# A change to a kernel

A Trainium2 kernel in Tile for eight cores. Each change is traced through the code before it is run; then its result is given, and at the end why.

## The inputs

From the reference program:

~~~python
kernel_name = 'mk_early_fusion_d1_tok_img1024_r4_38bcdd'
~~~

The reference program's inputs, by name, type and shape, before any split over the cores:

~~~text
x: bfloat16 [64, 3, 84, 84]
txt: bfloat16 [64, 77, 256]
L0_tok_W: bfloat16 [768, 256]
L0_attn_Wq: bfloat16 [256, 256]
L0_attn_Wk: bfloat16 [256, 256]
L0_attn_Wv: bfloat16 [256, 256]
L0_attn_gq: bfloat16 [16]
L0_attn_gk: bfloat16 [16]
L0_attn_Wo: bfloat16 [256, 256]
L0_attn_bo: bfloat16 [256]
L0_attn_ln_w: bfloat16 [256]
L0_attn_ln_b: bfloat16 [256]
L0_ffn_Wg: bfloat16 [256, 8]
L0_ffn_W1: bfloat16 [8, 256, 1024]
L0_ffn_b1: bfloat16 [8, 1024]
L0_ffn_W2: bfloat16 [8, 1024, 256]
L0_ffn_b2: bfloat16 [8, 256]
~~~

## The kernel

This version passes the check below.

~~~python
import concourse.bass as bass
import concourse.tile as tile
from concourse import mybir
BF = mybir.dt.bfloat16
F16 = mybir.dt.float16
F32 = mybir.dt.float32
I32 = mybir.dt.int32
U32 = mybir.dt.uint32
ALU = mybir.AluOpType
ACT = mybir.ActivationFunctionType
AX = mybir.AxisListType
NB, T, NI, NT, D = 8, 102, 25, 77, 256
E, F, CAP = 8, 1024, 3264
GROUPS = [(0, 2), (2, 5), (5, 8)]
EPS = 1e-5
THRESH, SHARP = 0.29514, 15.0
SL = 128
Q = 4
def input_shard_spec():
    m = ("core_a", "core_b", "hbm")
    return {"x": (m, None, None, None), "txt": (m, None, None)}
def kernel(tc, ins, outs):
    nc = tc.nc
    V, S, G, PE, SP = nc.vector, nc.scalar, nc.gpsimd, nc.tensor, nc.sync
    x, txt, out = ins["x"], ins["txt"], outs[0]
    PSUM = bass.MemoryType.PSUM
    from contextlib import ExitStack
    es = ExitStack()
    with es:
        cp = es.enter_context(tc.tile_pool(name="const", bufs=1))
        wk = es.enter_context(tc.tile_pool(name="work", bufs=2))
        psp = es.enter_context(tc.tile_pool(name="psp", bufs=4, space=PSUM))
        BANKS = {"ps": 4, "av": 2, "yp": 1, "lg": 1}
        def ps(name, shape=(128, 512), dt=F32, tag="ps"):
            return psp.tile(list(shape), dt, name=name, tag=tag, bufs=BANKS[tag])
        def after(later, earlier):
            tc.add_manual_dep(later.ins, earlier.ins.name,
                              mybir.DependencyInfo(mybir.DependencyClass.NoSync, mybir.DependencyReason.DATA),
                              reason="accumulation groups share a bank")
        def behind(later, earlier, why):
            tc.add_manual_dep(later.ins, earlier.ins.name,
                              mybir.DependencyInfo(mybir.DependencyClass.Sync, mybir.DependencyReason.DATA), reason=why)
        early = ExitStack()
        pre_p = early.enter_context(tc.tile_pool(name="early", bufs=1))
        xs = pre_p.tile([96, 5, 4, 84], BF, name="xs")
        xq = x[:, :, 0:80, :].rearrange("b c (pi j r) w -> j (b c) pi (r w)", pi=5, j=4)
        for j in range(4):
            (SP if j % 2 == 0 else S).dma_start(out=xs[24 * j:24 * j + 24].rearrange("p pi r w -> p pi (r w)"), in_=xq[j])
        Ht = pre_p.tile([NT, NB, D], BF, name="Ht")
        SP.dma_start(out=Ht[:], in_=txt[:, :, :].rearrange("b t d -> t b d"))
        wraw = {}
        for n in ("Wq", "Wk", "Wv", "Wo"):
            wraw[n] = cp.tile([128, 2, D], BF, name="r" + n)
        sv = cp.tile([128, 128], BF, name="sv")
        V.memset(sv[:], 0.0)
        SP.dma_start(out=sv[0:2, :], in_=ins["L0_attn_ln_w"][:].rearrange("(k p) -> k p", p=128))
        SP.dma_start(out=sv[2:4, :], in_=ins["L0_attn_ln_b"][:].rearrange("(k p) -> k p", p=128))
        ones = cp.tile([128, 128], BF, name="ones")
        G.memset(ones[:], 1.0)
        half = cp.tile([128, 8], F32, name="half")
        V.memset(half[:], -0.5)
        warm = cp.tile([1, 1], F32, name="warm")
        S.activation(warm[:], half[0:1, 0:1], ACT.Gelu)
        ident = cp.tile([128, 128], BF, name="ident")
        G.affine_select(out=ident[:], in_=ones[:], pattern=[[-1, 128]], compare_op=ALU.is_equal, fill=0.0,
                        base=0, channel_multiplier=1)
        for n in ("Wq", "Wk"):
            G.dma_start(out=wraw[n][:], in_=ins["L0_attn_" + n][:, :].rearrange("(k p) d -> p k d", p=128))
        tw = pre_p.tile([128, 6, D], BF, name="tw")
        G.dma_start(out=tw[:], in_=ins["L0_tok_W"][:, :].rearrange("(k p) d -> p k d", p=128))
        H = cp.tile([128, NB, D], F32, name="H")
        bo = cp.tile([128, D], BF, name="bo")
        wg = cp.tile([128, 2, E], BF, name="wg")
        b2 = cp.tile([128, E, D], BF, name="b2")
        W1 = cp.tile([128, E, 2, F], BF, name="W1")
        W2 = cp.tile([128, E, 8, D], BF, name="W2")
        b1r = cp.tile([128, E, 2, 128], BF, name="b1r")
        xp = pre_p.tile([96, 4, 400], BF, name="xp")
        scr = nc.dram_tensor("patch_scr", [600, 256], BF)
        for r in range(4):
            (S.copy if r % 2 == 0 else V.tensor_copy)(
                xp[:, r, :].rearrange("p (pw pi pj) -> p pw pi pj", pi=5, pj=5),
                xs[:, :, r, 0:80].rearrange("p pi (pj pw) -> p pw pi pj", pj=5))
        xst = SP.dma_start(out=scr[:, :].rearrange("r i -> (r i)").rearrange("(q j e) -> j q e", j=4, e=1600),
                           in_=xp[:].rearrange("p r e -> p (r e)"))
        un = pre_p.tile([128, 5, 256], BF, name="un")
        und = SP.dma_start(out=un[:120, :, :], in_=scr[:, :].rearrange("(a p) i -> p a i", p=120))
        upper = cp.tile([128, 128], BF, name="upper")
        hsel = cp.tile([128, 8], BF, name="hsel")
        htmp = cp.tile([128, 8], BF, name="htmp")
        G.affine_select(out=htmp[:], in_=ones[:, :8], pattern=[[-16, 8]], compare_op=ALU.is_ge, fill=0.0,
                        base=0, channel_multiplier=1)
        G.affine_select(out=hsel[:], in_=htmp[:], pattern=[[16, 8]], compare_op=ALU.is_ge, fill=0.0,
                        base=15, channel_multiplier=-1)
        hall = pre_p.tile([32, 4, 128], BF, name="hall")
        hall2 = pre_p.tile([32, 4, 128], BF, name="hall2")
        on4 = ones[:32, :].unsqueeze(1).broadcast_to([32, 4, 128])
        G.affine_select(out=hall[:], in_=on4, pattern=[[128, 4], [1, 128]], compare_op=ALU.is_ge, fill=0.0,
                        base=0, channel_multiplier=-16)
        G.affine_select(out=hall2[:], in_=hall[:], pattern=[[-128, 4], [-1, 128]], compare_op=ALU.is_ge, fill=0.0,
                        base=15, channel_multiplier=16)
        pk = pre_p.tile([32, 2, 16], F32, name="pk")
        G.affine_select(out=pk[:], in_=ones[:32, :32].rearrange("p (j k) -> p j k", j=2), pattern=[[-1, 2], [-2, 16]],
                        compare_op=ALU.is_equal, fill=0.0, base=0, channel_multiplier=1)
        vps = ps("vps", (128, 1024), BF)
        PE.transpose(vps[:, :4], sv[:4, :], ident[:4, :4])
        vT = cp.tile([128, 4], F32, name="vT")
        S.copy(vT[:], vps[:, :4])
        lnb = cp.tile([128, 2], BF, name="lnb")
        S.copy(lnb[:], vps[:, 2:4])
        wqk = cp.tile([128, 2, 2, D], BF, name="wqk")
        for i, n in enumerate(("Wq", "Wk")):
            for k in range(2):
                S.activation(wqk[:, k, i, :], wraw[n][:, k, :], ACT.Copy, scale=vT[:, k:k + 1])
        bps = ps("bps")
        for i, n in enumerate(("Wq", "Wk")):
            for m in range(2):
                for k in range(2):
                    mi = PE.matmul(bps[:, 2 * i + m:2 * i + m + 1], lhsT=wraw[n][:, k, 128 * m:128 * m + 128],
                                   rhs=lnb[:, k:k + 1], start=k == 0, stop=k == 1)
                    if i + m > 0 and k == 0:
                        after(mi, last)
                    last = mi
        bqk = cp.tile([128, 4], F32, name="bqk")
        S.copy(bqk[:], bps[:, :4])
        gv2 = cp.tile([2, 128], BF, name="gv2")
        G.dma_start(out=gv2[0:1, :], in_=ins["L0_attn_gq"][:].unsqueeze(0).unsqueeze(0).broadcast_to([1, 8, 16]))
        G.dma_start(out=gv2[1:2, :], in_=ins["L0_attn_gk"][:].unsqueeze(0).unsqueeze(0).broadcast_to([1, 8, 16]))
        cb = cp.tile([128, 1], F32, name="cb")
        G.memset(cb[:], -0.5 * SHARP * THRESH)
        G.affine_select(out=upper[:], in_=ones[:], pattern=[[1, 128]], compare_op=ALU.is_gt, fill=0.0,
                        base=0, channel_multiplier=-1)
        iof = cp.tile([128, 128], F32, name="iof")
        G.iota(iof[:], pattern=[[1, 128]], base=0, channel_multiplier=0, allow_small_or_imprecise_dtypes=True)
        ioe = cp.tile([128, E], F32, name="ioe")
        G.iota(ioe[:], pattern=[[SL, E]], base=0, channel_multiplier=0, allow_small_or_imprecise_dtypes=True)
        io16 = cp.tile([128, 128], F16, name="io16")
        G.tensor_scalar(io16[:], iof[:], -1000.0, 1.0, op0=ALU.add, op1=ALU.mult)
        onf = pre_p.tile([128, T], F32, name="onf")
        G.memset(onf[:], 1.0)
        shf = pre_p.tile([128, T], F32, name="shf")
        G.affine_select(out=shf[:], in_=onf[:], pattern=[[-1, T]], compare_op=ALU.is_equal, fill=0.0,
                        base=NI, channel_multiplier=1)
        shi = pre_p.tile([128, 4, NI], F32, name="shi")
        G.affine_select(out=shi[:], in_=onf[:, :NI].unsqueeze(1).broadcast_to([128, 4, NI]), pattern=[[-32, 4], [-1, NI]],
                        compare_op=ALU.is_equal, fill=0.0, base=0, channel_multiplier=1)
        trif = cp.tile([128, 8, 8], F32, name="trif")
        G.affine_select(out=trif[:], in_=onf[:, :64].rearrange("p (a b) -> p a b", a=8), pattern=[[1, 8], [-1, 8]],
                        compare_op=ALU.is_gt, fill=0.0, base=0, channel_multiplier=0)
        bsel = cp.tile([128, 4, SL], BF, name="bsel")
        G.affine_select(out=bsel[:], in_=ones[:].unsqueeze(1).broadcast_to([128, 4, SL]), pattern=[[-1, 4], [0, SL]],
                        compare_op=ALU.is_equal, fill=0.0, base=0, channel_multiplier=1)
        row0 = cp.tile([128, 128], BF, name="row0")
        G.affine_select(out=row0[:], in_=ones[:], pattern=[[0, 128]], compare_op=ALU.is_equal, fill=0.0,
                        base=0, channel_multiplier=1)
        RW = 3 * T + 128
        ress = [cp.tile([128, RW], F16, name=f"res{j}") for j in range(8)]
        for t_ in ress:
            G.memset(t_[:, 4 * T:], 0.0)
        for b_ in (b2, b1r):
            G.memset(b_[:], 0.0)
        for n in ("Wv", "Wo"):
            S.dma_start(out=wraw[n][:], in_=ins["L0_attn_" + n][:, :].rearrange("(k p) d -> p k d", p=128))
        hl = G.dma_start(out=H[NI:T, :, :], in_=txt[:, :, :].rearrange("b t d -> t b d"))
        rest = [hl,
                SP.dma_start(out=bo[:], in_=ins["L0_attn_bo"][:].unsqueeze(0).broadcast_to([128, D])),
                SP.dma_start(out=wg[:], in_=ins["L0_ffn_Wg"][:, :].rearrange("(k p) e -> p k e", p=128)),
                SP.dma_start(out=b2[0:1], in_=ins["L0_ffn_b2"][:, :].unsqueeze(0)),
                SP.dma_start(out=b1r[0:4], in_=ins["L0_ffn_b1"][:, :].rearrange("e (a f p) -> f e a p", a=2, p=128))]
        for w_ in rest:
            behind(w_, xst, "loads needed later queue behind the patches")
        for e in range(E):
            for w_ in (SP.dma_start(out=W1[:, e, :, :], in_=ins["L0_ffn_W1"][e].rearrange("(k p) f -> p k f", p=128)),
                       SP.dma_start(out=W2[:, e, :, :], in_=ins["L0_ffn_W2"][e].rearrange("(f p) d -> p f d", p=128))):
                behind(w_, und, "expert weights load behind the patches")
        def rsqrt(xv, rows, n, tag):
            y = wk.tile([128, n], F32, name="rs_y", tag=tag + "y")
            t = wk.tile([128, n], F32, name="rs_t", tag=tag + "t")
            ti = wk.tile([128, n], I32, name="rs_i", tag=tag + "i")
            r = slice(0, rows)
            V.tensor_scalar(ti[r], xv.bitcast(I32), 1, None, op0=ALU.logical_shift_right)
            V.tensor_scalar(y[r].bitcast(I32), ti[r], -1, 0x5F3759DF, op0=ALU.mult, op1=ALU.add)
            for _ in range(2):
                V.tensor_tensor(t[r], y[r], y[r], op=ALU.mult)
                V.scalar_tensor_tensor(t[r], t[r], -0.5, xv, op0=ALU.mult, op1=ALU.mult)
                V.scalar_tensor_tensor(y[r], t[r], 1.5, y[r], op0=ALU.add, op1=ALU.mult)
            return y
        def lnln(mv, rows, nb, tag, eng=V):
            ab = wk.tile([128, 2, nb], F32, name="ab", tag=tag + "ab")
            r = slice(0, rows)
            V.tensor_scalar(ab[r, 0, :], mv[r, :, 1], EPS, None, op0=ALU.add)
            V.tensor_scalar(ab[r, 1, :], mv[r, :, 1], 1.0 + EPS, EPS * EPS, op0=ALU.mult, op1=ALU.add)
            if eng is G:
                y = wk.tile([128, 2 * nb], F32, name="rs", tag=tag + "rs")
                G.tensor_tensor(y[r], ab[r].rearrange("p a b -> p (a b)"), half[r, :2 * nb], op=ALU.pow)
            else:
                y = rsqrt(ab[r].rearrange("p a b -> p (a b)"), rows, 2 * nb, tag)
            sc = wk.tile([128, nb], F32, name="sc", tag=tag + "sc")
            V.scalar_tensor_tensor(sc[r], ab[r, 1, :], 0.5, y[r, 0:nb], op0=ALU.mult, op1=ALU.mult)
            V.tensor_tensor(sc[r], sc[r], y[r, nb:2 * nb], op=ALU.mult)
            return y, sc
        x1T = cp.tile([128, 2, NB, T], BF, name="x1T")
        qp = cp.tile([128, 2, 2, NB, T], BF, name="qp")
        kk = cp.tile([128, 2, NB, T], BF, name="kk")
        def qkproj(w, cols, nb, half, t0, rawt, sqt, tag):
            for c in range(4):
                i, m = c // 2, c % 2
                pt = ps("qk")
                for k in range(2):
                    PE.matmul(pt[:, :cols], lhsT=wqk[:, k, i, 128 * m:128 * m + 128], rhs=x1T[:, k, half:half + nb, t0:t0 + w],
                              start=k == 0, stop=k == 1)
                S.activation(rawt[:, c, :], pt[:, :cols], ACT.Identity, bias=bqk[:, c:c + 1])
                V.tensor_tensor(sqt[:, c, :], rawt[:, c, :], rawt[:, c, :], op=ALU.mult)
        def invnorm(ss, rows, n, tag):
            y = pre_p.tile([128, n], F32, name="in_y", tag=tag + "y")
            t = pre_p.tile([128, n], F32, name="in_t", tag=tag + "t")
            ti = pre_p.tile([128, n], I32, name="in_i", tag=tag + "i")
            rn = pre_p.tile([128, n], BF, name="rn", tag=tag + "rn")
            r = slice(0, rows)
            V.tensor_scalar(ti[r], ss.bitcast(I32), 1, None, op0=ALU.logical_shift_right)
            V.tensor_scalar(y[r].bitcast(I32), ti[r], -1, 0x5F1FFFF9, op0=ALU.mult, op1=ALU.add)
            V.tensor_tensor(t[r], y[r], ss, op=ALU.mult)
            V.tensor_tensor(t[r], t[r], y[r], op=ALU.mult)
            V.scalar_tensor_tensor(t[r], t[r], -2.38924456, y[r], op0=ALU.add, op1=ALU.mult)
            V.tensor_scalar(rn[r], t[r], -0.703952253, 1e12, op0=ALU.mult, op1=ALU.min)
            return rn
        rawt, rnt, ssts, scts = [], [], [], []
        stt_ = wk.tile([128, NB, 6], F32, name="stt_", tag="stt_")
        mvt = wk.tile([128, NB, 2], F32, name="mvt", tag="mvt")
        sct_ = cp.tile([128, NB], F32, name="sct_")
        def text_ln(q):
            for b in range(Q * q, Q * q + Q):
                V.bn_stats(stt_[:NT, b, :], Ht[:, b, :])
            for b in range(Q * q, Q * q + Q):
                V.bn_aggr(mvt[:NT, b, :], stt_[:NT, b, :])
            rt, sc = lnln(mvt[:, Q * q:Q * q + Q, :], NT, Q, f"lt{q}", V if q == 0 else G)
            V.tensor_copy(sct_[:NT, Q * q:Q * q + Q], sc[:NT, :])
            tp = ps("x1p", (128, 2, Q, 128), BF)
            for bb in range(Q):
                b = Q * q + bb
                x1 = wk.tile([128, D], BF, name="x1", tag="x1", bufs=4)
                V.tensor_scalar(x1[:NT], Ht[:, b, :], mvt[:NT, b, 0:1], rt[:NT, Q + bb:Q + bb + 1], op0=ALU.subtract, op1=ALU.mult)
                for m in range(2):
                    PE.transpose(tp[:, m, bb, :NT], x1[:NT, 128 * m:128 * m + 128], ident[:NT, :NT])
            for m in range(2):
                (S.copy if m == 0 else V.tensor_copy)(x1T[:, m, Q * q:Q * q + Q, NI:T], tp[:, m, :, :NT])
        def text_qk(q):
            raw = pre_p.tile([128, 4, Q * NT], BF, name=f"raw{q}")
            sq = pre_p.tile([128, 4, Q * NT], BF, name="sq", tag=f"sq{q}")
            rawt.append(raw)
            qkproj(NT, Q * NT, Q, Q * q, NI, raw, sq, f"t{q}")
            sst = ps("sst", tag="lg" if q == 0 else "yp")
            for bb in range(Q):
                for c in range(4):
                    o0 = 32 * bb + 8 * c
                    PE.matmul(sst[:NT, o0:o0 + 8], lhsT=sq[:, c, NT * bb:NT * bb + NT], rhs=hsel[:], start=True, stop=True)
            rnt.append(invnorm(sst[:NT, :128], NT, 128, f"it{q}"))
        def text_norm(q):
            tp = ps("rnp", (128, Q, 256), BF)[:32]
            for bb in range(Q):
                PE.transpose(tp[:, bb, :NT], rnt[q][:NT, 32 * bb:32 * bb + 32], ident[:NT, :NT])
            rnT = wk.tile([32, Q, NT], BF, name="rnT", tag="rnT")
            S.copy(rnT[:], tp[:, :, :NT])
            for v in range(6):
                c = v // 2 if v < 4 else v - 2
                rb = ps("rb")
                PE.matmul(rb[:, :Q * NT], lhsT=hrow[:, v, :], rhs=rnT[:].rearrange("h b t -> h (b t)"), start=True, stop=True)
                o = (qp[:, v // 2, v % 2, :, :] if v < 4 else kk[:, v - 4, :, :])[:, Q * q:Q * q + Q, NI:T]
                if v >= 4:
                    rs_ = wk.tile([128, Q * NT], BF, name="rs_", tag="rs_")
                    S.copy(rs_[:], rb[:, :Q * NT])
                    rb = rs_
                (V if v < 4 else G).tensor_tensor(o, rb[:, :Q * NT].rearrange("p (b t) -> p b t", b=Q),
                                rawt[q][:, c, :].rearrange("p (b t) -> p b t", b=Q), op=ALU.mult)
        text_ln(0)
        text_qk(0)
        par = pre_p.tile([32, 2], F32, name="par")
        V.reduce_sum(par[:], pk[:], axis=AX.X)
        hrow = cp.tile([32, 6, 128], BF, name="hrow")
        for v in range(6):
            if v < 4:
                V.tensor_scalar(hrow[:, v, :], hall2[:, v // 2, :], par[:, v % 2:v % 2 + 1], None, op0=ALU.mult)
            else:
                V.tensor_copy(hrow[:, v, :], hall2[:, v - 2, :])
        gps = ps("gps", (128, 1024), BF)
        PE.transpose(gps[:, :2], gv2[:, :], ident[:2, :2])
        gT = cp.tile([128, 2], F32, name="gT")
        V.tensor_copy(gT[:], gps[:, :2])
        gsel = cp.tile([128, 2, 2, 32], BF, name="gsel")
        V.memset(gsel[:], 0.0)
        for i in range(2):
            for m in range(2):
                V.tensor_scalar(gsel[:, i, m, 16 * i + 8 * m:16 * i + 8 * m + 8], hsel[:], gT[:, i:i + 1], None, op0=ALU.mult)
        unT = pre_p.tile([128, 2, NB, 96], BF, name="unT")
        V.memset(unT[:, :, :, 75:96], 0.0)
        for hf in range(2):
            tp = ps("ups", (128, 1024), BF)
            for a in range(5):
                PE.transpose(tp[:, 120 * a:120 * a + 120], un[:120, a, 128 * hf:128 * hf + 128], ident[:120, :120])
            (V.tensor_copy if hf == 0 else S.copy)(unT[:, hf, :, :75], tp[:, :600].rearrange("p (b u) -> p b u", b=NB))
        sti = wk.tile([128, 2, 6], F32, name="sti", tag="sti")
        mvi = wk.tile([128, 2, 2], F32, name="mvi", tag="mvi")
        emb = []
        for q in range(2):
            ep_ = ps("emb", tag="av")
            emb.append(ep_)
            n = 0
            for j in range(3):
                for hf in range(2):
                    for bb in range(Q):
                        PE.matmul(ep_[32 * bb:32 * bb + 32, :D], lhsT=unT[:, hf, Q * q + bb, j:96:3], rhs=tw[:, 2 * j + hf, :],
                                  start=n == 0, stop=n == 5)
                    n += 1
            V.bn_stats(sti[:, q, :], ep_[:, :D])
            V.bn_aggr(mvi[:, q, :], sti[:, q, :])
        ri, sci = lnln(mvi, 128, 2, "li", G)
        for q in range(2):
            x1 = wk.tile([128, D], BF, name="x1i", tag="x1i")
            V.tensor_scalar(x1[:], emb[q][:, :D], mvi[:, q, 0:1], ri[:, 2 + q:3 + q], op0=ALU.subtract, op1=ALU.mult)
            tp = ps("x1ip", (128, 1024), BF, tag="lg" if q == 0 else "yp")
            for m in range(2):
                PE.transpose(tp[:, 128 * m:128 * m + 128], x1[:, 128 * m:128 * m + 128], ident[:])
            (V.tensor_copy if q == 0 else S.copy)(
                x1T[:, :, Q * q:Q * q + Q, 0:NI], tp[:, :256].rearrange("p (m b t) -> p m b t", m=2, b=Q)[:, :, :, :NI])
        text_norm(0)
        rawi = pre_p.tile([128, 4, NB * NI], BF, name="rawi")
        sqi = pre_p.tile([128, 4, NB * NI], BF, name="sqi")
        qkproj(NI, NB * NI, NB, 0, 0, rawi, sqi, "i")
        ssi = ps("ssi", tag="lg")
        for q in range(2):
            for c in range(4):
                PE.matmul(ssi[:100, 32 * q + 8 * c:32 * q + 8 * c + 8], lhsT=sqi[:, c, 100 * q:100 * q + 100], rhs=hsel[:],
                          start=True, stop=True)
        rni = invnorm(ssi[:100, :64], 100, 64, "ii")
        tp = ps("rnpi", (128, 1024), BF, tag="yp")
        for q in range(2):
            PE.transpose(tp[:32, 100 * q:100 * q + 100], rni[:100, 32 * q:32 * q + 32], ident[:100, :100])
        rnTi = wk.tile([32, 200], BF, name="rnTi", tag="rnTi")
        S.copy(rnTi[:], tp[:32, :200])
        for v in (0, 1, 4, 2, 3, 5):
            c = v // 2 if v < 4 else v - 2
            rb = ps("rbi")
            PE.matmul(rb[:, :NB * NI], lhsT=hrow[:, v, :], rhs=rnTi[:], start=True, stop=True)
            o = (qp[:, v // 2, v % 2, :, :] if v < 4 else kk[:, v - 4, :, :])[:, :, 0:NI]
            V.tensor_tensor(o, rb[:, :NB * NI].rearrange("p (b t) -> p b t", b=NB),
                            rawi[:, c, :].rearrange("p (b t) -> p b t", b=NB), op=ALU.mult)
        sc2 = cp.tile([128, NB, 2], F32, name="sc2")
        G.memset(sc2[:, :, 0], 1.0)
        def v_scale(q):
            sps = ps("sps", tag="yp")
            PE.matmul(sps[:T, 0:Q], lhsT=shf[:NT, :], rhs=sct_[:NT, Q * q:Q * q + Q], start=True, stop=False, skip_group_check=True)
            for bb in range(Q):
                PE.matmul(sps[:NI, bb:bb + 1], lhsT=shi[:, bb, :], rhs=sci[:, q:q + 1],
                          start=False, stop=bb == Q - 1, skip_group_check=True)
            V.tensor_copy(sc2[:T, Q * q:Q * q + Q, 1], sps[:T, :Q])
        v_scale(0)
        for q in range(2):
            for bb in range(Q):
                (V.tensor_copy if bb % 2 == 0 else S.copy)(H[0:NI, Q * q + bb, :], emb[q][32 * bb:32 * bb + NI, :D])
        for b in range(NB):
            G.tensor_tensor(H[:T, b, :], H[:T, b, :], bo[:T, :], op=ALU.add)
        GR = [{"gi": gi, "b0": b0, "nb": b1 - b0} for gi, (b0, b1) in enumerate(GROUPS)]
        state = {}
        cnt = cp.tile([128, 17], F32, name="cnt")
        V.memset(cnt[:], 0.0)
        top = cp.tile([1, 8], F32, name="top")
        V.memset(top[:], 0.0)
        mv2 = cp.tile([128, NB, 2], F32, name="mv2")
        def stage2(b):
            gt = wk.tile([128, 2, 16], F32, name="gt", tag="gt", bufs=3)
            gv = wk.tile([128, D], BF, name="gv", tag="gv", bufs=3)
            vp = ps("vp")
            for k in range(2):
                last = PE.matmul(vp[:T, :D], lhsT=x1T[:, k, b, :], rhs=wraw["Wv"][:, k, :], start=k == 0, stop=k == 1)
            n = 0
            for v in range(6):
                i, m = (0, v // 2) if v < 4 else (1, v - 4)
                mi = PE.matmul(vp[:T, 256:288], lhsT=qp[:, m, v % 2, b, :] if i == 0 else kk[:, m, b, :], rhs=gsel[:, i, m, :],
                               start=v == 0, stop=v == 5)
                if v == 0:
                    after(mi, last)
            V.tensor_tensor(gt[:T], vp[:T, 256:288].rearrange("p (a h) -> p a h", a=2),
                            sc2[:T, b, :].unsqueeze(2).broadcast_to([T, 2, 16]), op=ALU.mult)
            V.tensor_tensor(gv[:T].rearrange("p (h d) -> p h d", d=16), vp[:T, :D].rearrange("p (h d) -> p h d", d=16),
                            gt[:T, 1, :].unsqueeze(2).broadcast_to([T, 16, 16]), op=ALU.mult)
            yield
            for j in range(4):
                sp = ps("sp")
                for m in range(2):
                    PE.matmul(sp[:T, 2 * T * m:2 * T * m + 2 * T], lhsT=kk[32 * j:32 * j + 32, m, b, :],
                              rhs=qp[32 * j:32 * j + 32, m, :, b, :], start=True, stop=True)
                res = ress[4 * (b % 2) + j]
                S.activation(res[:T, :4 * T], sp[:T, :4 * T], ACT.Tanh, bias=cb[:T, 0:1], scale=0.5 * SHARP)
                if j % 2 == 1:
                    yield
            av = ps("av", tag="av")
            PE.matmul(av[:, :D], lhsT=ones[:T, :], rhs=gv[:T, :], start=True, stop=False, skip_group_check=True)
            for j in range(4):
                res = ress[4 * (b % 2) + j]
                for s4 in range(4):
                    h = 8 * (s4 // 2) + 2 * j + s4 % 2
                    mi = PE.matmul(av[:, 16 * h:16 * h + 16], lhsT=res[:T, T * s4:T * s4 + 128], rhs=gv[:T, 16 * h:16 * h + 16],
                                   start=False, stop=(j == 3 and s4 == 3), skip_group_check=True)
            coll = wk.tile([128, D], BF, name="coll", tag="coll")
            V.tensor_tensor(coll[:T].rearrange("p (h d) -> p h d", d=16), av[:T, :D].rearrange("p (h d) -> p h d", d=16),
                            gt[:T, 0, :].unsqueeze(2).broadcast_to([T, 16, 16]), op=ALU.mult)
            yield
            tp = ps("cp", (128, 1024), BF)
            for m in range(2):
                PE.transpose(tp[:, 128 * m:128 * m + T], coll[:T, 128 * m:128 * m + 128], ident[:T, :T])
            cT = wk.tile([128, 2, T], BF, name="cT", tag="cT")
            V.tensor_copy(cT[:], tp[:, :256].rearrange("p (m t) -> p m t", m=2)[:, :, :T])
            yield
            for k in range(2):
                PE.matmul(av[:T, 256:512], lhsT=cT[:, k, :], rhs=wraw["Wo"][:, k, :], start=k == 0, stop=k == 1)
            V.tensor_tensor(H[:T, b, :], H[:T, b, :], av[:T, 256:512], op=ALU.add)
            st2 = wk.tile([128, 6], F32, name="st2", tag="st2")
            V.bn_stats(st2[:T, :], H[:T, b, :])
            V.bn_aggr(mv2[:T, b, :], st2[:T, :])
        acc = cp.tile([128, 24], BF, name="acc")
        V.memset(acc[:], 0.0)
        for gd in GR:
            gd["x2"] = cp.tile([128, gd["nb"], D], BF, name=f"x2_{gd['gi']}")
            G.memset(gd["x2"][96:128], 0.0)
            gd["pm"] = cp.tile([128, gd["nb"], 8], F32, name=f"pm_{gd['gi']}")
            G.memset(gd["pm"][96:128], 0.0)
            gd["n"] = cp.tile([1, 12], I32, name=f"n32_{gd['gi']}")
            for j, c_ in enumerate((1, SL, 4, 2)):
                G.memset(gd["n"][:, 8 + j:9 + j], c_)
        def stage3(gd):
            gi, b0, nb, x2, pm, n32 = (gd[n] for n in ("gi", "b0", "nb", "x2", "pm", "n"))
            a2 = wk.tile([128, nb], F32, name="a2", tag="a2")
            V.tensor_scalar(a2[:T], mv2[:T, b0:b0 + nb, 1], EPS, None, op0=ALU.add)
            r2 = wk.tile([128, nb], F32, name="r2", tag="r2")
            G.tensor_tensor(r2[:T], a2[:T], half[:T, :nb], op=ALU.pow)
            nm = wk.tile([128, nb], F32, name="nm", tag="nm")
            V.scalar_tensor_tensor(nm[:T], mv2[:T, b0:b0 + nb, 0], -1.0, r2[:T], op0=ALU.mult, op1=ALU.mult)
            lgp = ps("lgp", tag="lg")
            x2T = wk.tile([128, nb, 2, T], BF, name="x2T", tag="x2T", bufs=1)
            for i in range(nb):
                if i % 2 == 0:
                    S.activation(x2[:T, i, :], H[:T, b0 + i, :], ACT.Identity, bias=nm[:T, i:i + 1], scale=r2[:T, i:i + 1])
                else:
                    V.tensor_scalar(x2[:T, i, :], H[:T, b0 + i, :], mv2[:T, b0 + i, 0:1], r2[:T, i:i + 1],
                                    op0=ALU.subtract, op1=ALU.mult)
            yield
            tp = ps("x2p", (128, nb, 2, 128), BF)
            for i in range(nb):
                for m in range(2):
                    PE.transpose(tp[:, i, m, :T], x2[:T, i, 128 * m:128 * m + 128], ident[:T, :T])
            V.tensor_copy(x2T[:], tp[:, :, :, :T])
            yield
            last = None
            for i in range(nb):
                for k in range(2):
                    mi = PE.matmul(lgp[:T, 8 * i:8 * i + 8], lhsT=x2T[:, i, k, :], rhs=wg[:, k, :], start=k == 0, stop=k == 1)
                    if last is not None and k == 0:
                        after(mi, last)
                    last = mi
            lg = wk.tile([128, nb, 8], F32, name="lg", tag="lg")
            S.copy(lg[:T].rearrange("p b e -> p (b e)"), lgp[:T, :8 * nb])
            mx = wk.tile([128, nb, 8], F32, name="mx", tag="mx")
            ix = wk.tile([128, nb, 8], U32, name="ix", tag="ix")
            for i in range(nb):
                V.max(mx[:T, i, :], lgp[:T, 8 * i:8 * i + 8])
            for i in range(nb):
                V.max_index(ix[:T, i, :], mx[:T, i, :], lg[:T, i, :])
            mk = cp.tile([128, nb, 24], BF, name=f"mk_{gi}")
            gd["mk"] = mk
            V.tensor_tensor(mk[:T, :, 0:16].rearrange("p b (k e) -> p b k e", k=2),
                            iof[:T, 0:8].unsqueeze(1).unsqueeze(1).broadcast_to([T, nb, 2, 8]),
                            ix[:T, :, 0:2].unsqueeze(3).broadcast_to([T, nb, 2, 8]), op=ALU.is_equal)
            V.tensor_tensor(mk[:T, :, 16:24], mk[:T, :, 0:8], mk[:T, :, 8:16], op=ALU.add)
            yield
            pp = lgp[:T, 32:32 + 24 * nb].rearrange("p (b e) -> p b e", e=24)
            mi = PE.matmul(pp, lhsT=upper[:T, :T], rhs=mk[:T], start=True, stop=False, skip_group_check=True)
            after(mi, last)
            for sh in range(1, nb):
                PE.matmul(pp[:, sh:nb, :], lhsT=ones[:T, :T], rhs=mk[:T, 0:nb - sh, :], start=False, stop=False, skip_group_check=True)
            last = PE.matmul(pp, lhsT=ones[:T, :T], rhs=acc[:T, :].unsqueeze(1).broadcast_to([T, nb, 24]),
                             start=False, stop=True, skip_group_check=True)
            for i in range(nb):
                mi = PE.matmul(lgp[0:1, 128:136], lhsT=ones[:T, 0:1], rhs=mk[:T, i, 16:24], start=i == 0, stop=i == nb - 1)
                if i == 0:
                    after(mi, last)
            V.tensor_scalar(n32[:, 0:8], lgp[0:1, 128:136], 1.0, float(SL), op0=ALU.max, op1=ALU.min)
            V.tensor_tensor(top[:], top[:], lgp[0:1, 128:136], op=ALU.max)
            V.scalar_tensor_tensor(pm[:T], mk[:T, :, 16:24], -1000.0, pp[:, :, 16:24], op0=ALU.mult, op1=ALU.add)
            Sm = late.tile([128, nb, E, SL], BF, name="S_", tag="S_")
            gd["S"] = Sm
            for e in range(E):
                for i in range(nb):
                    V.tensor_scalar(Sm[:, i, e, :], io16[:, :SL], pm[:, i, e:e + 1], None, op0=ALU.is_equal)
            lp = cp.tile([128, nb, 24], F32, name=f"lp_{gi}")
            gd["lp"] = lp
            V.tensor_copy(lp[:T], pp)
            for i in range(nb):
                G.tensor_tensor(acc[:T, 0:16], acc[:T, 0:16], mk[:T, i, 0:16], op=ALU.add)
            yield
            if gi < len(GROUPS) - 1:
                row = wk.tile([128, nb, 8], F32, name="row", tag="row")
                V.tensor_tensor(row[:T], lp[:T, :, 16:24], ioe[:T].unsqueeze(1).broadcast_to([T, nb, 8]), op=ALU.add)
                idf = wk.tile([128, 2, nb], F32, name="idf", tag="idf")
                rw = wk.tile([128, nb, 8], F32, name="rw", tag="rw")
                for kk_ in range(2):
                    V.tensor_tensor(rw[:T], row[:T], mk[:T, :, 8 * kk_:8 * kk_ + 8], op=ALU.mult)
                    V.reduce_sum(idf[:T, kk_, :], rw[:T], axis=AX.X)
                idx = cp.tile([128, 2, nb], U32, name=f"idx_{gi}")
                gd["idx"] = idx
                V.tensor_scalar(idx[:T], idf[:T], float(E * SL - 1), None, op0=ALU.min)
            d = wk.tile([128, nb, 8], F32, name="d", tag="d")
            V.tensor_tensor(d[:T], mx[:T, :, 0:1].broadcast_to([T, nb, 8]), lg[:T], op=ALU.subtract)
            th = wk.tile([128, nb, 8], F32, name="th", tag="th")
            S.activation(th[:T], d[:T], ACT.Tanh, scale=0.5)
            nu = wk.tile([128, nb, 8], F32, name="nu", tag="nu")
            V.tensor_scalar(nu[:T], th[:T], -1.0, 1.0, op0=ALU.mult, op1=ALU.add)
            V.tensor_scalar(th[:T], th[:T], 1.0, None, op0=ALU.add)
            V.reciprocal(th[:T], th[:T])
            V.tensor_tensor(nu[:T], nu[:T], th[:T], op=ALU.mult)
            z = wk.tile([128, nb], F32, name="z", tag="z")
            V.reduce_sum(z[:T], nu[:T], axis=AX.X)
            V.tensor_tensor(nu[:T], nu[:T], mk[:T, :, 8:16], op=ALU.mult)
            w12 = cp.tile([128, 2, nb], F32, name=f"w12_{gi}")
            gd["w12"] = w12
            V.reduce_sum(w12[:T, 1, :], nu[:T], axis=AX.X)
            V.tensor_scalar(z[:T], z[:T], 1e-9, 1.0, op0=ALU.mult, op1=ALU.add)
            V.tensor_tensor(z[:T], z[:T], w12[:T, 1, :], op=ALU.add)
            V.reciprocal(w12[:T, 0, :], z[:T])
            V.tensor_tensor(w12[:T, 1, :], w12[:T, 1, :], w12[:T, 0, :], op=ALU.mult)
        def exchange():
            thr = cp.tile([128, 16], F32, name="thr")
            state["thr"] = thr
            cps = ps("cps", tag="lg")
            PE.matmul(cps[:, :16], lhsT=ones[:T, :], rhs=acc[:T, 0:16], start=True, stop=True)
            V.tensor_copy(cnt[:, :16], cps[:, :16])
            V.reduce_max(cnt[0:1, 16:17], top[:], axis=AX.X)
            call = cp.tile([128, 8, 17], F32, name="call")
            with tc.collective(replica_groups=[list(range(8))], shared_outs=[call[:]], sems=1) as cc:
                (rs,) = cc.sems
                cc.remote_dma_broadcast_einops(call[:], cnt[:], remote_sem=rs, repeat="R p f -> S p R f")
                cc.wait_inc(rs, 16, acquire=[call[:]])
            pid = V.partition_id()
            pre = cp.tile([128, 8, 16], F32, name="pre")
            big = cp.tile([1, 2], F32, name="big")
            V.reduce_max(big[:, 0:1], call[0:1, :, 16], axis=AX.X)
            flag = cp.tile([1, 1], I32, name="flag")
            V.tensor_scalar(flag[:], big[:, 0:1], float(SL), None, op0=ALU.is_gt)
            state["flag"] = flag
            V.tensor_tensor(pre[:], call[:, :, 0:16], trif[:].rearrange("p a b -> p (a b)")[:, bass.ds(pid * 8, 8)].unsqueeze(2).broadcast_to([128, 8, 16]),
                            op=ALU.mult)
            off = cp.tile([128, 8], F32, name="off")
            V.reduce_sum(thr[:], pre[:].rearrange("p r e -> p e r"), axis=AX.X)
            V.reduce_sum(off[:], call[:, :, 0:8].rearrange("p r e -> p e r"), axis=AX.X)
            V.tensor_tensor(thr[:, 8:16], thr[:, 8:16], off[:], op=ALU.add)
            V.tensor_scalar(thr[:], thr[:], -1.0, float(CAP), op0=ALU.mult, op1=ALU.add)
        def experts(gd):
            gi, nb, x2, Sm = gd["gi"], gd["nb"], gd["x2"], gd["S"]
            gd["ydr"] = nc.dram_tensor(f"y_rows{gi}", [E * SL, D], BF)
            xes, hs, ys = {}, {}, {}
            ET = mybir.EngineType
            shp = {}
            for eng, et in ((PE, ET.PE), (S, ET.Activation), (V, ET.DVE)):
                _, nv = nc.values_load_multi_w_load_instructions(
                    gd["n"][0:1, :], engines=[et], min_val=1, max_val=SL,
                    skip_runtime_bounds_check_because="clamped to 1..SL when written")
                one, wide, four, two = nv[8:12]
                rg = [eng.shape_register(8 * (gi % 2) + e) for e in range(E)]
                rows2 = (one, one) if et == ET.PE else (wide, four) if et == ET.Activation else (wide, two)
                for e in range(E):
                    shp[et, e] = rg[e]
                for h in range(0, E, 4):
                    eng.move_shape(rg[h:h + 4], [[(one, nv[e]), rows2, (one, one), (one, one)] for e in range(h, h + 4)])
                if et == ET.PE:
                    rg = [eng.shape_register(16 + 8 * (gi % 2) + e) for e in range(E)]
                    for e in range(E):
                        shp["PE4", e] = rg[e]
                    for h in range(0, E, 4):
                        eng.move_shape(rg[h:h + 4], [[(one, nv[e]), (wide, four), (one, one), (one, one)] for e in range(h, h + 4)])
            def dispatch(ep):
                dp = ps("dp")[:].rearrange("p (a m s) -> p a m s", a=2, m=2)
                last = None
                for e2 in range(2):
                    for m in range(2):
                        for i in range(nb):
                            mi = PE.matmul(dp[:, e2, m, :].shape_from_register(shp[ET.PE, 2 * ep + e2]),
                                           lhsT=x2[:, i, 128 * m:128 * m + 128],
                                           rhs=Sm[:, i, 2 * ep + e2, :].shape_from_register(shp[ET.PE, 2 * ep + e2]),
                                           start=i == 0, stop=i == nb - 1)
                            if i == 0 and last is not None:
                                after(mi, last)
                            last = mi
                xe = late.tile([128, 2, 2, SL], BF, name="xe", tag="xe")
                for e2 in range(2):
                    r = shp[ET.DVE, 2 * ep + e2]
                    V.tensor_copy(xe[:, e2, :, :].shape_from_register(r), dp[:, e2, :, :].shape_from_register(r))
                xes[ep] = xe
            def layer1(e):
                hT = hTs[state.setdefault("hn", 0) % 3]
                state["hn"] += 1
                hs[e] = hT
                for a in range(2):
                    hp = ps("hp", (128, 4, SL))
                    PE.matmul(hp[:].shape_from_register(shp["PE4", e]), lhsT=b1r[:, e, a, :],
                              rhs=bsel[:].shape_from_register(shp["PE4", e]), start=True, stop=False, skip_group_check=True)
                    for f in range(4):
                        for m in range(2):
                            PE.matmul(hp[:, f, :].shape_from_register(shp[ET.PE, e]),
                                      lhsT=W1[:, e, m, 128 * (4 * a + f):128 * (4 * a + f) + 128],
                                      rhs=xes[e // 2][:, e % 2, m, :].shape_from_register(shp[ET.PE, e]),
                                      start=False, stop=(f == 3 and m == 1), skip_group_check=True)
                    r = shp[ET.Activation, e]
                    S.activation(hT[:, 4 * a:4 * a + 4, :].shape_from_register(r), hp[:].shape_from_register(r), ACT.Gelu)
            def layer2(e):
                ep, e2 = e // 2, e % 2
                if e2 == 0:
                    ys[ep] = ps("yp", (128, 2, D), tag="yp")
                yp = ys[ep]
                mi = PE.matmul(yp[:, e2, :], lhsT=row0[:], rhs=b2[:, e, :], start=True, stop=False)
                if "ylast" in state:
                    after(mi, state["ylast"])
                for f in range(8):
                    mi = PE.matmul(yp[:, e2, :], lhsT=hs[e][:, f, :], rhs=W2[:, e, f, :], start=False, stop=f == 7)
                state["ylast"] = mi
                if e2 == 1:
                    y = late.tile([128, 2, D], BF, name="y", tag="y" if gi < len(GROUPS) - 1 else f"yl{ep}", bufs=2 if gi < len(GROUPS) - 1 else 1)
                    if gi < len(GROUPS) - 1:
                        S.copy(y[:], yp[:])
                    else:
                        for h in range(2):
                            S.activation(y[:, h, :], yp[:, h, :], ACT.Copy, scale=gd["ws"][:, 2 * ep + h:2 * ep + h + 1])
                    gd.setdefault("y", []).append(y)
                    if gi < len(GROUPS) - 1:
                        SP.dma_start(out=gd["ydr"][256 * ep:256 * ep + 256, :].rearrange("(e s) d -> s e d", e=2), in_=y[:])
            dispatch(0)
            for e in range(E + 1):
                if e < E:
                    layer1(e)
                    if e % 2 == 0 and e // 2 + 1 < 4:
                        dispatch(e // 2 + 1)
                if e > 0:
                    layer2(e - 1)
                yield
        def weights(gd):
            gi, b0, nb = gd["gi"], gd["b0"], gd["nb"]
            mk, lp, w12, thr = gd["mk"], gd["lp"], gd["w12"], state["thr"]
            kf = cp.tile([128, nb, 16], F32, name=f"kf{gi}")
            gd["kf"] = kf
            V.tensor_tensor(kf[:T], lp[:T, :, 0:16], thr[:T].unsqueeze(1).broadcast_to([T, nb, 16]), op=ALU.is_lt)
            V.tensor_tensor(kf[:T], kf[:T], mk[:T, :, 0:16], op=ALU.mult)
            for kk_ in range(2):
                V.tensor_tensor(kf[:T, :, 8 * kk_:8 * kk_ + 8], kf[:T, :, 8 * kk_:8 * kk_ + 8],
                                w12[:T, kk_, :].unsqueeze(2).broadcast_to([T, nb, 8]), op=ALU.mult)
            wt = cp.tile([128, nb, 2], F32, name=f"wt{gi}")
            gd["wt"] = wt
            V.reduce_sum(wt[:T], kf[:T].rearrange("p b (k e) -> p b k e", k=2), axis=AX.X)
            if gi == len(GROUPS) - 1:
                wf = cp.tile([128, nb, 8], BF, name="wf")
                V.tensor_tensor(wf[:T], kf[:T, :, 0:8], kf[:T, :, 8:16], op=ALU.add)
                wsp = ps("wsp", tag="lg")
                last = None
                for e in range(E):
                    for i in range(nb):
                        mi = PE.matmul(wsp[:, e:e + 1], lhsT=gd["S"][:T, i, e, :], rhs=wf[:T, i, e:e + 1], start=i == 0, stop=i == nb - 1)
                        if i == 0 and last is not None:
                            after(mi, last)
                        last = mi
                ws = cp.tile([128, E], F32, name="ws")
                V.tensor_copy(ws[:], wsp[:, :E])
                gd["ws"] = ws
        def store(gd, i, fin, pool=None):
            b0 = gd["b0"]
            ev = (pool or evp).tile([128, 8, D], BF, name="ev", tag="ev")
            with tc.collective(replica_groups=[list(range(8))], shared_outs=[ev[:T]], sems=1) as cc:
                (rs,) = cc.sems
                cc.remote_dma_broadcast_einops(ev[:T], fin, remote_sem=rs, repeat="R p f -> S p R f")
                cc.wait_inc(rs, 16, acquire=[ev[:T]])
            ov = out[:, :, :].rearrange("(r b) t d -> t r b d", r=8)
            SP.dma_start(out=ov[0:96, :, b0 + i, :], in_=ev[0:96])
            (S if gd["gi"] == len(GROUPS) - 1 else G).dma_start(out=ov[96:T, :, b0 + i, :], in_=ev[96:T])
        def combine(gd):
            gi, b0, nb = gd["gi"], gd["b0"], gd["nb"]
            wt, idx = gd["wt"], gd["idx"]
            for i in range(nb):
                fin = late.tile([128, D], BF, name="fin", tag="fin")
                hy = late.tile([128, D], F32, name="hy", tag="hy")
                for kk_ in range(2):
                    yk = late.tile([128, D], BF, name="yk", tag=f"yk{kk_}")
                    G.indirect_dma_start(out=yk[:T, :], out_offset=None, in_=gd["ydr"][:, :],
                                         in_offset=bass.IndirectOffsetOnAxis(ap=idx[:T, kk_, i:i + 1], axis=0))
                    V.scalar_tensor_tensor(hy[:T] if kk_ == 0 else fin[:T, :], yk[:T, :], wt[:T, i, kk_:kk_ + 1],
                                           H[:T, b0 + i, :] if kk_ == 0 else hy[:T], op0=ALU.mult, op1=ALU.add)
                store(gd, i, fin[:T, :])
        def slots_T(gd):
            gd["ST"] = []
            for i in range(gd["nb"]):
                sp = ps("swp", (128, E, 128), BF)
                for e in range(E):
                    PE.transpose(sp[:, e, :T], gd["S"][:T, i, e, :], ident[:T, :T])
                ST = late.tile([128, E, T], BF, name="ST", tag=f"ST{i}", bufs=1)
                (V.tensor_copy if i % 2 == 0 else S.copy)(ST[:], sp[:, :, :T])
                gd["ST"].append(ST)
        def combine_last(gd):
            ops = [ps("op", tag="av" if i < 2 else "lg") for i in range(gd["nb"])]
            for e in range(E):
                for i in range(gd["nb"]):
                    PE.matmul(ops[i][:T, :D], lhsT=gd["ST"][i][:, e, :], rhs=gd["y"][e // 2][:, e % 2, :], start=e == 0, stop=e == E - 1)
                    if i == gd["nb"] - 1 and e < E - 1:
                        yield
            for i in range(gd["nb"]):
                fin = late.tile([128, D], BF, name="fin", tag="fin")
                V.tensor_tensor(fin[:T, :], ops[i][:T, :D], H[:T, gd["b0"] + i, :], op=ALU.add)
                store(gd, i, fin[:T, :])
        def dense(dp_):
            for gd in GR:
                nb, b0 = gd["nb"], gd["b0"]
                n = nb * T
                wd = dp_.tile([128, 3, E], F32, name="wd", tag="wd")
                V.tensor_tensor(wd[:T, :nb], gd["kf"][:T, :, 0:8], gd["kf"][:T, :, 8:16], op=ALU.add)
                tp = ps("xdp", (128, nb, 2, 128), BF)
                for i in range(nb):
                    for m in range(2):
                        PE.transpose(tp[:, i, m, :T], gd["x2"][:T, i, 128 * m:128 * m + 128], ident[:T, :T])
                xd = dp_.tile([128, 2, 3, T], BF, name="xd", tag="xd")
                V.tensor_copy(xd[:, :, :nb, :].rearrange("p m b t -> p b m t"), tp[:, :, :, :T])
                ac = dp_.tile([128, 3, D], F32, name="ac", tag="ac")
                V.tensor_copy(ac[:T, :nb], H[:T, b0:b0 + nb, :])
                for e in range(E):
                    hd = dp_.tile([128, 8, 3 * T], BF, name="hd", tag="hd")
                    for f in range(8):
                        hp = ps("hd_")
                        PE.matmul(hp[:, :n], lhsT=b1r[:, e, f // 4, :], rhs=bsel[:, f % 4, 0:1].broadcast_to([128, n]), start=True, stop=False)
                        for m in range(2):
                            PE.matmul(hp[:, :n], lhsT=W1[:, e, m, 128 * f:128 * f + 128],
                                      rhs=xd[:, m, :nb, :].rearrange("p b t -> p (b t)"), start=False, stop=m == 1)
                        S.activation(hd[:, f, :n], hp[:, :n], ACT.Gelu)
                    for i in range(nb):
                        yp = ps("yd", tag="av")
                        PE.matmul(yp[:T, :D], lhsT=row0[:, :T], rhs=b2[:, e, :], start=True, stop=False)
                        for f in range(8):
                            PE.matmul(yp[:T, :D], lhsT=hd[:, f, T * i:T * i + T], rhs=W2[:, e, f, :], start=False, stop=f == 7)
                        V.scalar_tensor_tensor(ac[:T, i, :], yp[:T, :D], wd[:T, i, e:e + 1], ac[:T, i, :], op0=ALU.mult, op1=ALU.add)
                for i in range(nb):
                    fin = dp_.tile([128, D], BF, name="find", tag="fin")
                    V.tensor_copy(fin[:T], ac[:T, i, :])
                    store(gd, i, fin[:T, :], dp_)
        def step(g, n=1):
            for _ in range(n):
                if next(g, "end") == "end":
                    return False
            return True
        att = [stage2(b) for b in range(NB)]
        rt_ = [stage3(gd) for gd in GR]
        ex = [experts(gd) for gd in GR]
        plan = {3: ("r0", "r0"), 4: ("r0", "r0"), 5: ("x0", "x0 r0"), 6: ("x0", "x0 r1"), 7: ("x0 r1", "x0 r1"),
                8: ("x0 r1", "x0 r1"), 9: ("x0 r2", "x1 r2")}
        def fill(r, part):
            for w in plan.get(r, ("", ""))[part].split():
                step((rt_ if w[0] == "r" else ex)[int(w[1])])
        for r in range(-1, NB + 2):
            if 0 <= r < NB:
                step(att[r])
            if 0 <= r - 2 < NB:
                step(att[r - 2])
            if 0 <= r - 1 < NB:
                step(att[r - 1])
            fill(r, 0)
            if 0 <= r + 1 < NB:
                step(att[r + 1])
            if 0 <= r < NB:
                step(att[r])
            if r == 0:
                text_ln(1)
                text_qk(1)
            if r == 1:
                text_norm(1)
                v_scale(1)
                early.close()
                fast = es.enter_context(ExitStack())
                late = fast.enter_context(tc.tile_pool(name="late", bufs=2, reuse_waits="tile"))
                evp = fast.enter_context(tc.tile_pool(name="evp", bufs=3, reuse_waits="tile"))
                hTs = [late.tile([128, 8, SL], BF, name=f"hT{j}", bufs=1) for j in range(3)]
                for t_ in hTs:
                    G.memset(t_[:], 0.0)
            fill(r, 1)
            if 0 <= r - 1 < NB:
                step(att[r - 1])
        step(rt_[2])
        step(ex[1], 2)
        step(rt_[2])
        step(ex[1], 2)
        step(rt_[2])
        step(ex[1])
        exchange()
        step(rt_[2])
        step(ex[1])
        weights(GR[0])
        combine(GR[0])
        slots_T(GR[2])
        step(ex[1], 9)
        weights(GR[1])
        weights(GR[2])
        step(ex[2], 3)
        combine(GR[1])
        last_ = combine_last(GR[2])
        for e in range(3, E + 1):
            step(ex[2])
            if e % 2 == 0:
                step(last_, 2)
        step(last_, 9)
        fast.close()
        flag = nc.values_load(state["flag"][0:1, 0:1], min_val=0, max_val=1, skip_runtime_bounds_check_because="a comparison")
        with tc.If(flag > 0):
            with tc.tile_pool(name="dense", bufs=2) as dp_:
                dense(dp_)
~~~

## The check

Each version is built for the chip and then run in the instruction-level simulator with its race detector on. The run must end, and the outputs must be finite and agree with the reference within bounds. A version can fail by a data race, a semaphore race, a deadlock, NaN or inf, wrong values, a read of memory that it has not written, or a refusal by the build. The simulator fills memory that was never written with NaN and refuses most reads of bytes that still belong to an earlier tile. Tile gives a tile its slot at its first write; tiles of one tag take their slots in the order in which the code first writes them, while other ready work may be reordered; a deadlock over slots is found when the kernel is built.

## Change 1, to the kernel above

~~~diff
--- before.py
+++ after.py
@@ -427,6 +427,10 @@
             gd["n"] = cp.tile([1, 12], I32, name=f"n32_{gd['gi']}")
             for j, c_ in enumerate((1, SL, 4, 2)):
                 G.memset(gd["n"][:, 8 + j:9 + j], c_)
+        def onehot(gd, ep):
+            for e in (2 * ep, 2 * ep + 1):
+                for i in range(gd["nb"]):
+                    V.tensor_scalar(gd["S"][:, i, e, :], io16[:, :SL], gd["pm"][:, i, e:e + 1], None, op0=ALU.is_equal)
         def stage3(gd):
             gi, b0, nb, x2, pm, n32 = (gd[n] for n in ("gi", "b0", "nb", "x2", "pm", "n"))
             a2 = wk.tile([128, nb], F32, name="a2", tag="a2")
@@ -488,9 +492,8 @@
             V.scalar_tensor_tensor(pm[:T], mk[:T, :, 16:24], -1000.0, pp[:, :, 16:24], op0=ALU.mult, op1=ALU.add)
             Sm = late.tile([128, nb, E, SL], BF, name="S_", tag="S_")
             gd["S"] = Sm
-            for e in range(E):
-                for i in range(nb):
-                    V.tensor_scalar(Sm[:, i, e, :], io16[:, :SL], pm[:, i, e:e + 1], None, op0=ALU.is_equal)
+            for ep in range(1 if gi < len(GROUPS) - 1 else 4):
+                onehot(gd, ep)
             lp = cp.tile([128, nb, 24], F32, name=f"lp_{gi}")
             gd["lp"] = lp
             V.tensor_copy(lp[:T], pp)
@@ -633,6 +636,8 @@
                         SP.dma_start(out=gd["ydr"][256 * ep:256 * ep + 256, :].rearrange("(e s) d -> s e d", e=2), in_=y[:])
             dispatch(0)
             for e in range(E + 1):
+                if e % 2 == 0 and e // 2 + 1 < 4 and gi < len(GROUPS) - 1:
+                    onehot(gd, e // 2 + 1)
                 if e < E:
                     layer1(e)
                     if e % 2 == 0 and e // 2 + 1 < 4:
~~~

### Trace

1. The hunks in order.
   - Hunk 1 adds `onehot(gd, ep)`. It writes `gd["S"][:, i, e, :]` for experts 2ep and 2ep+1, reading `io16` and `gd["pm"]` on the Vector engine.
   - Hunk 2 replaces the full loop in `stage3` over E and nb with `onehot` for ep 0 only (groups 0 and 1) or ep 0..3 (group 2). Tile `S_`, tag `S_`, pool `late`, bufs=2.
   - Hunk 3 adds `onehot(gd, e // 2 + 1)` in `experts`, at e = 0, 2, 4, for groups 0 and 1.

2. Names. `onehot` is defined in the kernel body before `stage3`, and reads `gd["S"]` and `gd["pm"]`. `gd["S"] = Sm` stands directly before the first call. `gd["pm"]` is set in the preceding loop. `gi` exists in `experts` through `gi, nb, x2, Sm = gd["gi"], ...`. The operands equal those of the removed instruction: bf16 output, F16 input, F32 pointer scalar at [128,1]. Nothing new for the engine.

3. Coverage for groups 0 and 1. Stage3 writes experts 0,1. At e=0 onehot(1) writes 2,3; at e=2 onehot(2) writes 4,5; at e=4 onehot(3) writes 6,7; at e=6, 6//2+1 = 4 fails the test; e=8 gives 5 and fails. All eight are written once.

4. Readers of S. `dispatch(0)` reads experts 0,1, written in stage3. At e=0, `layer1(0)` then `dispatch(1)` reads 2,3; onehot(1) stands earlier in that same trip. At e=2 dispatch(2) reads 4,5 after onehot(2); at e=4 dispatch(3) reads 6,7 after onehot(3). Each write precedes its read in code, so Tile records the dependency. Other readers, `weights` (its last-group branch) and `slots_T(GR[2])`, use only group 2, which gets all four pairs in stage3.

5. Is `pm` still the right data at the later writes? It is a `cp` tile with its own name `pm_{gi}`, bufs=1, written by the initial G.memset on rows 96:128 and once by `V.scalar_tensor_tensor(pm[:T], ...)`. Nothing overwrites it. `io16` is a constant.

6. Slots of tag `S_`: two slots, three tiles. Group 2's tile takes group 0's slot, and its first write must wait for all group 0 accesses. Where is group 2's S written relative to group 0's last onehot? The order of plan trips is needed.
   - r0 steps: r=3 gives two, r=4 two, r=5 one in part 1 after x0. Stage3 yields: after x2, after transposes, after mk, after the acc adds, then the end. The S write is in segment 4, at r=4 part 1.
   - x0 steps: r=5 two, r=6 two, r=7 two, r=8 two: eight trips, e=0..7. At r=9 only x1 appears; ex[0]'s trip e=8 is never counted in the plan unless r=5 part 0 `x0`, part 1 `x0`, r=6 `x0`,`x0`, r=7 `x0`,`x0`, r=8 `x0`,`x0`. The first next() runs dispatch(0) and e=0, so eight steps cover e=0..7, leaving layer2(7).

7. That count conflicts with passing code: group 0's ep 3 store would be missing. Loop range is `range(-1, NB + 2)`, thus r to 9, and the plan's r=9 is `("x0 r2", "x1 r2")`. Step 6 misread it: part 0 at r=9 holds x0, the ninth trip, e=8. Resolved.

8. Group 1: r1 steps at r=6, 7, 7, 8, 8 part 1: five in all, S written in step four at r=8 part 0. The x0 trip e=4 (last onehot of group 0) is the fifth x0 step, r=7 part 0. Group 1 takes the second slot with no wait.

9. Group 2: r2 steps at r=9 twice, then step(rt_[2]) as third; the fourth, which writes S, comes after `step(ex[1], 2)`. Group 0's last dispatch(3) was at r=7, long earlier. No access to group 0's S follows the new first write, so no cycle and no stale write.

10. Group 1's own trips: x1 at r=9 is e=0; then 2 steps give e=1,2; then 2 give e=3,4. `onehot` at e=4 writes slot 1 while group 2 holds slot 0. Different bytes.

11. Does onehot on the Vector queue deadlock against `xe` or PSUM? In trip e=0, onehot(1) needs only pm and the S slot already held; it waits on no matmul. The dispatch matmuls wait on it, and `xe` copies follow it. All edges run forward.

12. Shape registers: dispatch reads S through shape_from_register with at most SL columns; onehot writes all 128. For the unwritten regions of S seen by any reader, step 4 leaves none. Whether a runtime-shaped read is tracked at tile or full-extent granularity is not printed; a wider reading, covering the [128] columns, stays inside one [i, e] row already written.

13. Vector moves: the pair's two SBUF inputs, `io16` and pm, both start at partition 0, so the mixed-quadrant hang in the Trainium skill's VectorE page does not apply.

14. Weighing: no fault found. The riskiest new access is dispatch(ep+1) reading pairs written late, closed by `onehot(gd, e // 2 + 1)` ahead of `dispatch(e // 2 + 1)` in the same trip. A pass is forecast.

Verdict before the run: it passes the check (chance of passing: 94 in 100).

### Result

The version passed the check.

## Why change 1 passed

A near version produced NaN or inf:

~~~text
concourse.bass_interp.WorkerFailure: Worker process crashed during simulation: 1 (exit code 1), 2 (exit code 1), 3 (exit code 1), 4 (exit code 1), 5 (exit code 1), 6 (exit code 1), 7 (exit code 1), 8 (exit code 1)
Worker 1 raised bass_rust.NonfiniteError: swp_2348 has 4608 nan elements, 4.411764705882353%
(The other workers' errors are in this exception's `raised`, and on stderr.)
~~~

From that version to this one:

~~~diff
--- before.py
+++ after.py
@@ -493,5 +493,6 @@
             Sm = late.tile([128, nb, E, SL], BF, name="S_", tag="S_")
             gd["S"] = Sm
-            onehot(gd, 0)
+            for ep in range(1 if gi < len(GROUPS) - 1 else 4):
+                onehot(gd, ep)
             lp = cp.tile([128, nb, 24], F32, name=f"lp_{gi}")
             gd["lp"] = lp
@@ -636,5 +637,5 @@
             dispatch(0)
             for e in range(E + 1):
-                if e % 2 == 0 and e // 2 + 1 < 4:
+                if e % 2 == 0 and e // 2 + 1 < 4 and gi < len(GROUPS) - 1:
                     onehot(gd, e // 2 + 1)
                 if e < E:
~~~

The fragile place is group 2. `slots_T(GR[2])` transposes `gd["S"][:T, i, e, :]` for all eight experts, and it is called before the first `step(ex[2], 3)`. A one-hot write left to `experts` would therefore come after that read. `for ep in range(1 if gi < len(GROUPS) - 1 else 4)` makes `stage3` write all four pairs for group 2, and `gi < len(GROUPS) - 1` stops `experts` from rewriting them. Groups 0 and 1 have no such reader: only `dispatch` reads their tiles, and `onehot(gd, e // 2 + 1)` stands before `dispatch(e // 2 + 1)` in the same trip.

The near version's `stage3` wrote only `onehot(gd, 0)` for every group, so experts 2 to 7 of group 2 were unwritten when `slots_T` ran. The message names `swp`, the PSUM tile of those transposes. 4608 NaN of 104448 (128 x 8 x 102) equals 6 experts x 128 slots x 6 rows. Likely the other rows met finite bytes left in the slot by earlier data, so the NaN undercounts the unwritten part; no run isolates this.

The check gives the first half of the rule: unwritten memory is NaN. The other half is Tile's: it draws dependencies from the accesses already traced, so a read traced before its write does not wait for it.

On a chip. No chip run of this version is shown, and a pass in the simulator leaves that open.

The trace in hindsight. The forecast was right. Step 4 decided it: it named `slots_T(GR[2])` and `weights` as the other readers and noted that group 2 gets all four pairs in `stage3`. The near version's NaN in `swp` confirms that reader. The last step instead called the later `dispatch` reads the riskiest access.

Step 6 is false: "at r=9 only x1 appears; ex[0]'s trip e=8 is never counted". The plan's entry is `9: ("x0 r2", "x1 r2")`, so x0 has nine steps, e = 0 to 8; step 7 corrects it.

The run settles the slot doubts of steps 6 to 11 for the simulator. Step 12 left the tracking of runtime-shaped reads open as not printed; the pass raised no fault there.

To carry over. When the writes of one tile are split up and deferred to just before one consumer, list every other reader of that tile, per group, and check in the driver's call order that each comes after the writes it needs.
